# A change to a kernel

A Trainium2 kernel in raw Bass. Each change is traced through the code before it is run; then its result is given, and at the end why.

## The inputs

The reference program's inputs, by name, type and shape:

~~~text
L0_attn_x: float32 [8, 1024, 256]
L0_attn_w_qkv: float32 [768, 256]
L0_attn_w_proj: float32 [256, 256]
L0_attn_b_proj: float32 [256]
L0_ffn_gate_w: float32 [16, 256]
L0_ffn_gate_b: float32 [16]
L0_ffn_We1: float32 [16, 256, 128]
L0_ffn_be1: float32 [16, 128]
L0_ffn_We2: float32 [16, 128, 256]
L0_ffn_be2: float32 [16, 256]
L0_ffn_We3: float32 [16, 256, 128]
L0_ffn_be3: float32 [16, 128]
L0_ffn_ws1: float32 [256, 256]
L0_ffn_bs1: float32 [256]
L0_ffn_ws2: float32 [256, 256]
L0_ffn_bs2: float32 [256]
L0_ffn_ws3: float32 [256, 256]
L0_ffn_bs3: float32 [256]
~~~

## The kernel

This version passes the check below. Parts that the changes do not touch are left out, as marked.

~~~python
from contextlib import ExitStack
import numpy as np
import concourse.bass as bass
from concourse import mybir
FP32, BF16 = mybir.dt.float32, mybir.dt.bfloat16
I32, U32 = mybir.dt.int32, mybir.dt.uint32
ALU, ACT, AX = mybir.AluOpType, mybir.ActivationFunctionType, mybir.AxisListType
P = 128
BATCHES, SEQ, C = 8, 1024, 256
TOKENS = BATCHES * SEQ
NT = SEQ // P
KC = C // P
E, GROUPS, INTER = 16, 4, 128
PER_GROUP = E // GROUPS
SHARED = 2 * INTER
HALF = SEQ // 2
HEADS, HD = 16, 16
# ... lines 18 to 24 stand in the diff
SPARE_TILES = TILES - 2 * TOKENS // P
XG_ROWS = SPARE + SPARE_TILES * P
TQ = P * 2
# ... lines 28 to 34 stand in the diff
    def __init__(self, k, q=0, n=4):
        self.k, self.q, self.n = k, q, n
    def __add__(self, d):
        return At(self.k + d, self.q, self.n)
    def times(self, m, d=0):
        if isinstance(self.q, int):
            return m * (self.n * self.q + self.k) + d
        return self.q * (m * self.n) + (m * self.k + d)
    def slot(self, n):
        return self.k % n
    def turn(self, n, m, d=0):
        if isinstance(self.q, int):
            return m * ((self.n * self.q + self.k) // n) + d
        return self.q * (m * (self.n // n)) + (m * (self.k // n) + d)
def wait(eng, sem, count):
    if not isinstance(count, int) or count > 0:
        eng.wait_ge(sem, count)
def apart(eng, passed):
    eng.sem_inc(passed, 1)
class Chain:
    def __init__(self, eng, sem, base=0, passed=None):
        self.eng, self.sem, self.base, self.n, self.passed = eng, sem, base, 0, passed
    def did(self, ins):
        self.n += 1
        ins.then_inc(self.sem, 1)
    def settle(self):
        self.eng.wait_ge(self.sem, self.base + self.n)
        if self.passed is not None:
            apart(self.eng, self.passed)
    def then(self, ins):
        self.did(ins)
        self.settle()
def allocate(nc, ctx):
    m = Names()
    def sb(name, shape, dt=FP32):
        return ctx.enter_context(nc.sbuf_tensor(name, shape, dt))
# ... lines 71 to 79 stand in the diff
    m.ws3 = sb("ws3", [P, KC, SHARED])
# ... lines 81 to 85 left out
    m.ident = sb("ident", [P, P])
    m.ones3 = sb("ones3", [P, P], BF16)
    m.ones_b = sb("ones_b", [P, P], BF16)
    m.before = sb("before", [P, P], BF16)
    m.rev = sb("rev", [P, E])
    m.earlier = sb("earlier", [P, GROUPS, GROUPS])
    m.region0 = sb("region0", [P, E])
    m.part = sb("part", [P, 1])
    m.tile_no = sb("tile_no", [P, 2])
# ... lines 95 to 97 left out
    m.pad = sb("pad", [P, ROW])
    m.rows = sb("rows", [P, 2 * NT * ROW])
    m.xnT = sb("xnT", [P, KC, SEQ])
    m.work = sb("work", [P, 4 * HALF])
# ... lines 102 to 111 left out
    m.rr = sb("rr", [P, 2, NT])
# ... lines 113 to 116 left out
    m.pr = sb("pr", [P, NT, E])
    m.sc = sb("sc", [P, NT, E])
    m.ms = sb("ms", [P, NT, E])
# ... lines 120 to 127 stand in the diff
    m.mn = sb("mn", [P, NT * GROUPS, 1])
# ... lines 129 to 131 left out
    m.gt = sb("gt", [P, NT, GROUPS, GROUPS])
# ... lines 133 to 139 stand in the diff
    m.carry = sb("carry", [P, E])
# ... lines 141 to 149 left out
    m.tabr = sb("tabr", [P, 2])
# ... lines 151 to 160 stand in the diff
    m.v_sb = sb("v_sb", [P, 2, KC, P + 1])
# ... lines 162 to 168 stand in the diff
    m.yl = m.rows[:, 0:2 * NT * C].rearrange("p (k n) -> p k n", k=2)
    m.yl2 = m.w13[:, 0:2 * NT * C].rearrange("p (k n) -> p k n", k=2)
# ... lines 171 to 184 stand in the diff
    m.passed = sem("waits_passed")
    made, loaded, split, bounced, zeroed = (sem(n) for n in (
        "setup_pool_steps", "bias_loaded", "bias_split", "bias_bounced", "rows_zeroed"))
    chain_s = sem("setup_dve_steps")
# ... lines 189 to 206 stand in the diff
                          d.x.rearrange("b (p j) c -> b p (j c)", p=P)[0]).then_inc(m.x_in, 16)
            for dst, src in m.loads:
                act.dma_start(dst, src).then_inc(m.weights_in, 16)
        @block.vector
# ... lines 211 to 217 stand in the diff
            nc.vector.tensor_copy(parts[:, 1], bias_r).then_inc(split, 1)
            dve.wait_ge(split, 2)
            ch.then(nc.vector.tensor_tensor(bias_f, bias_r, parts[:, 1], ALU.subtract))
            nc.vector.tensor_copy(parts[:, 2], bias_f).then_inc(split, 1)
# ... lines 222 to 224 left out
        def _(pool):
            ch = Chain(pool, made)
            small = dict(allow_small_or_imprecise_dtypes=True)
            ch.did(nc.gpsimd.memset(m.ident[:], 0.0))
            ch.did(nc.gpsimd.memset(m.ones3[:], 0.0))
            ch.did(nc.gpsimd.memset(m.before[:], 0.0))
            ch.did(nc.gpsimd.memset(m.earlier[:], 0.0))
            ch.did(nc.gpsimd.memset(m.head_mask[:], 1.0))
# ... lines 233 to 238 stand in the diff
            ch.did(nc.gpsimd.iota(m.tile_no[:], [[P, 2]], base=0, channel_multiplier=1, **small))
            ch.settle()
            ch.did(nc.gpsimd.affine_select(out=m.ident[:], in_=m.ident[:], compare_op=ALU.not_equal, fill=1.0,
                                           base=0, pattern=[[-1, P]], channel_multiplier=1))
            ch.did(nc.gpsimd.affine_select(out=m.ones3[:], in_=m.ones3[:], compare_op=ALU.is_ge, fill=1.0,
                                           base=-3, pattern=[[0, P]], channel_multiplier=1))
            ch.did(nc.gpsimd.affine_select(out=m.before[:], in_=m.before[:], compare_op=ALU.is_ge, fill=1.0,
                                           base=0, pattern=[[-1, P]], channel_multiplier=1))
            ch.did(nc.gpsimd.affine_select(out=m.earlier[:], in_=m.earlier[:], compare_op=ALU.is_ge, fill=1.0,
                                           base=0, pattern=[[-1, GROUPS], [1, GROUPS]], channel_multiplier=0))
            hm = m.head_mask[:].rearrange("p (h d) -> p h d", d=HD)
            ch.did(nc.gpsimd.affine_select(out=hm, in_=hm, compare_op=ALU.is_ge, fill=0.0, base=0,
# ... lines 251 to 258 stand in the diff
            ch.did(nc.gpsimd.affine_select(out=m.head_of[:], in_=m.head_of[:], compare_op=ALU.is_ge, fill=0.0,
# ... lines 260 to 266 stand in the diff
    s.rstd_ready = sem(f"rstd_ready{layer}")
# ... lines 268 to 281 left out
    s.y_added = sem(f"y_added{layer}")
# ... lines 283 to 290 stand in the diff
    s.meta_steps = sem(f"meta_steps{layer}")
    s.meta_written = sem(f"meta_written{layer}")
    scattered = [sem(f"scattered{layer}_{h}") for h in range(2)]
    padded = sem(f"padded{layer}")
    if layer == 0:
        x_in, weights_in, loads = m.x_in, m.weights_in, m.loads
        later_in, spare_out = sem("later_weights_in"), sem("spare_out")
    xT_ps, logits_ps, rank_ps = m.bank[0:2], m.bank[2], m.bank[3]
    h1_ps, h3_ps = m.bank[4:6], m.bank[6:8]
    y_ps = [logits_ps[:, C:2 * C], rank_ps[:, C:2 * C]]
    logits = logits_ps[:, 0:NT * E].rearrange("p (i e) -> p i e", e=E)
    ranks = rank_ps[:, 0:(NT + 1) * E].rearrange("p (i e) -> p i e", e=E)
    def batches(eng, body):
        body(At(0, n=2))
        body(At(1, n=2))
# ... lines 306 to 309 left out
        body(At(BATCHES - 1, n=2))
    def is_last(b):
# ... lines 312 to 318 stand in the diff
            with sp.Fori(1, BATCHES) as b:
                sp.dma_start(m.xres[:, bass.ds(b, 1), :, :].rearrange("p b j c -> p (b j c)"),
                             xv[bass.ds(b, 1)].rearrange("b p n -> (b p) n")).then_inc(x_in, 16)
                sp.wait_ge(x_in, b * 16 + 16)
                apart(sp, m.passed)
            for dst, src in later:
                sp.dma_start(dst, src).then_inc(later_in, 16)
            for i in range(SPARE_TILES):
                sp.dma_start(d.xg[SPARE + i * P:SPARE + (i + 1) * P, :], m.pad[:]).then_inc(spare_out, 16)
# ... lines 328 to 331 left out
        def _(sp):
# ... lines 333 to 342 left out
        def _(pe):
            def transpose(b, g):
                pe.wait_ge(s.xn_ready, b.times(1, 1))
                for c in range(KC):
                    n = g * KC + c
                    wait(pe, s.xT_copied, b.times(4, n - 1))
                    for j in range(4):
                        last = nc.tensor.transpose(xT_ps[n % 2][:, j * P:(j + 1) * P],
                                                   m.xs[b.slot(2)][:, 4 * g + j, c * P:(c + 1) * P], m.ident[:])
                    last.then_inc(s.xT_ready, 1)
            def gate(b):
                pe.wait_ge(s.xT_copied, b.times(4, 4))
                wait(pe, s.y_added, b.times(NT, -1))
                for i in range(NT):
                    for c in range(KC):
                        last = nc.tensor.matmul(logits_ps[:, i * E:(i + 1) * E], m.xnT[:, c, i * P:(i + 1) * P],
                                                m.gate_w[:, c, :], start=c == 0, stop=c == KC - 1)
                last.then_inc(s.logits_ready, 1)
            def up(b, u):
                g, mi = divmod(u, 2)
                wait(pe, s.gated_ready, b.times(4, u - 1))
                for ws, bank, ready in ((m.ws1, h1_ps[mi], s.h1_ready), (m.ws3, h3_ps[mi], s.h3_ready)):
                    for c in range(KC):
                        last = nc.tensor.matmul(bank[:], ws[:, c, mi * P:(mi + 1) * P],
                                                m.xnT[:, c, g * HALF:(g + 1) * HALF],
                                                start=c == 0, stop=c == KC - 1)
                    last.then_inc(ready, 1)
            def down(b, g, tiles=range(NT // 2)):
                pe.wait_ge(s.gated_ready, b.times(4, 2 * g + 2))
                pe.wait_ge(s.shift_ready, b.times(1, 1))
                for t in tiles:
                    if t == 1:
                        wait(pe, s.rank_read, b.times(1, 1 if g or is_last(b) else 0))
                    wait(pe, s.y_added, b.times(NT, 4 * g + t - 1))
# ... lines 377 to 383 stand in the diff
                wait(pe, s.rank_read, b.times(1))
                wait(pe, s.y_added, b.times(NT, 0 if is_last(b) else 4))
# ... lines 386 to 400 left out
            transpose(At(0, n=2), 0)
# ... lines 402 to 408 stand in the diff
                up(b, 2)
# ... lines 410 to 419 left out
                down(b, 1, range(0, 2))
# ... lines 421 to 433 stand in the diff
                act.wait_ge(s.rstd_ready, b.times(1, 1))
# ... lines 435 to 444 left out
            def silu(b, u):
                mi = u % 2
                act.wait_ge(s.h1_ready, b.times(4, u + 1))
                nc.scalar.activation(m.silu[:, mi, :], h1_ps[mi][:], ACT.Silu,
                                     bias=m.bs1[:, mi:mi + 1]).then_inc(s.silu_ready, 1)
# ... lines 450 to 466 left out
        def _(dve):
# ... lines 468 to 536 left out
            def second(b, ch):
                ch.then(nc.vector.scalar_tensor_tensor(
                    m.ms2[:].rearrange("p i e -> p (i e)"), m.chosen[:, 0].rearrange("p i e -> p (i e)"), -3e38,
                    m.ms[:].rearrange("p i e -> p (i e)"), ALU.mult, ALU.add))
# ... lines 541 to 551 stand in the diff
                ch.then(TT(m.pos[:], ranks[:, 0:NT, :], per_expert(m.carry), ALU.add))
                TT(m.carry[:], m.carry[:], ranks[:, NT, :], ALU.add).then_inc(s.rank_read, 1)
# ... lines 554 to 560 stand in the diff
            def table(ch):
# ... lines 562 to 567 left out
                a, b_, step = m.nt, m.inc_a, 1
                while step < E:
                    ch.did(nc.vector.tensor_copy(b_[:, 0:step], a[:, 0:step]))
                    ch.then(TT(b_[:, step:], a[:, step:], a[:, 0:E - step], ALU.add))
                    a, b_, step = b_, (m.inc_b if b_ is m.inc_a else m.inc_a), 2 * step
# ... lines 573 to 580 left out
                nc.vector.scalar_tensor_tensor(m.tabf[:, 2:4], m.tile_no[:], float(P), m.first[:], ALU.mult,
                                               ALU.add).then_inc(s.table_ready, 1)
            def table_rows(ch):
# ... lines 584 to 591 stand in the diff
                wait(dve, s.meta_written, b.times(1))
# ... lines 593 to 637 left out
            nc.vector.tensor_copy(m.carry[:], m.region0[:])
# ... lines 639 to 646 stand in the diff
                pool.wait_ge(s.stats_ready, b.times(1, 1))
                wait(pool, scattered[b.slot(2)], b.turn(2, 16 * 2 * NT))
# ... lines 649 to 652 left out
                nc.gpsimd.tensor_scalar(m.nmr[:], m.mr[:], -1.0, None, ALU.mult).then_inc(s.rstd_ready, 1)
            def body(b):
# ... lines 655 to 657 left out
                xs = m.xs[b.slot(2)]
                pool.wait_ge(s.xn_ready, b.times(1, 1))
# ... lines 660 to 669 stand in the diff
                for k in range(2):
                    for i in range(NT):
                        nc.gpsimd.indirect_dma_start(
                            out=d.xg, out_offset=bass.IndirectOffsetOnAxis(ap=m.slots[:, b.slot(2), k, i:i + 1], axis=0),
                            in_=xs[:, i, :], in_offset=None).then_inc(scattered[b.slot(2)], 16)
            small = dict(allow_small_or_imprecise_dtypes=True)
# ... lines 676 to 678 left out
            for h in range(2):
                pool.wait_ge(scattered[h], 16 * NT * BATCHES)
def routed_stage(nc, m, d, sem, layer):
# ... lines 682 to 820 stand in the diff
    s = Names()
    s.routed_in = sem("routed_in")
    s.combined = sem("combined")
# ... lines 824 to 843 left out
    xT_ps, kv_ps, ctx_ps, q_ps = (m.bank[2 * n:2 * n + 2] for n in range(4))
    out_ps, oT_ps, proj_ps = kv_ps, ctx_ps, q_ps
    xn = m.xn
    W = P + CH
    def batches(eng, body):
        body(At(0, n=1))
# ... lines 850 to 854 left out
    with nc.Block() as block:
# ... lines 856 to 858 left out
            def load(b):
                wait(sp, s.combined, b.times(1))
                sp.dma_start(m.yl, yv[bass.ds(b.times(1), 1)].rearrange("b p k n -> (b p) k n")
                             ).then_inc(s.routed_in, 16)
            batches(sp, load)
        @block.tensor
        def _(pe):
            def transpose(b):
                pe.wait_ge(s.a_xn_ready, b.times(1, 1))
                for n in range(4):
                    g, c = divmod(n, KC)
                    wait(pe, s.a_xT_copied, b.times(4, n - 1))
                    for j in range(4):
                        last = nc.tensor.transpose(xT_ps[n % 2][:, j * P:(j + 1) * P],
                                                   xn[:, 4 * g + j, c * P:(c + 1) * P], m.ident[:])
                    last.then_inc(s.a_xT_ready, 1)
# ... lines 875 to 904 left out
            def transpose_out(b, i):
                pe.wait_ge(s.out_scaled, b.times(NT, i + 1))
                wait(pe, s.oT_copied, b.times(NT, i - 1))
# ... lines 908 to 911 left out
            def project(b, i):
                pe.wait_ge(s.oT_copied, b.times(NT, i + 1))
                wait(pe, s.proj_added, b.times(NT, i - 1))
# ... lines 915 to 921 stand in the diff
# ... lines 922 to 941 left out
        def _(act):
# ... lines 943 to 955 left out
            def body(b):
# ... lines 957 to 974 left out
                for i in range(NT):
                    act.wait_ge(s.oT_ready, b.times(NT, i + 1))
                    wait(act, s.proj_ready, b.times(NT, i - 1))
                    nc.scalar.copy(m.oT[:, i % 2, :], oT_ps[i % 2][:, 0:C]).then_inc(s.oT_copied, 1)
# ... lines 979 to 983 left out
        def _(dve):
# ... lines 985 to 994 stand in the diff
                    last = nc.vector.bn_stats(
                        m.stat[:, i, :], m.xres[:, bass.ds(b.times(1), 1), i, :].rearrange("p b c -> p (b c)"))
                ch.did(last)
                ch.settle()
                wait(dve, s.a_rstd_ready, b.times(1))
# ... lines 1000 to 1049 left out
def final_stage(nc, m, d, sem):
    routed_in = [sem(f"f_routed_in{h}") for h in range(2)]
    added, stored, steps_s = sem("f_added"), sem("f_stored"), sem("f_steps")
    buf = [m.yl, m.yl2]
    def batches(eng, body):
        body(At(0, n=2))
        body(At(1, n=2))
# ... lines 1057 to 1059 left out
    with nc.Block() as block:
        @block.sync
        def _(sp):
            yv = d.yt.rearrange("(k b p j) c -> b p k (j c)", k=2, b=BATCHES, p=P)
            def load(b):
                wait(sp, added, b.times(1, -1))
                sp.dma_start(buf[b.slot(2)], yv[bass.ds(b.times(1), 1)].rearrange("b p k n -> (b p) k n")
                             ).then_inc(routed_in[b.slot(2)], 16)
            batches(sp, load)
# ... lines 1069 to 1079 stand in the diff
            ov = d.out.rearrange("b (p j) c -> b p (j c)", p=P)
            def store(b):
                act.wait_ge(added, b.times(1, 1))
# ... lines 1083 to 1086 left out
            act.wait_ge(stored, 16 * BATCHES)
def build(nc, drams):
# ... lines 1089 to 1092 left out
    d.w13 = drams["w13"]
    d.w2 = drams["w2"]
# ... lines 1095 to 1101 left out
    d.be13 = drams["be13"]
    d.biases = drams["biases"]
# ... lines 1104 to 1110 stand in the diff
            return ctx.enter_context(nc.semaphore(name))
# ... lines 1112 to 1125 left out
    w13 = np.concatenate([a[f + "We1"], a[f + "We3"]], axis=2)
# ... lines 1127 to 1153 left out
~~~

## The check

Each version is built for the chip and then run in the instruction-level simulator with its race detector on. The run must end, and the outputs must be finite and agree with the reference within bounds. A version can fail by a data race, a semaphore race, a deadlock, NaN or inf, wrong values, a read of memory that it has not written, or a refusal by the build. The simulator fills memory that was never written with NaN and refuses most reads of bytes that still belong to an earlier tile.

## Change 1, to the kernel above

~~~diff
--- before.py
+++ after.py
@@ -18,7 +18,7 @@
 CH = P // HD
 LN_EPS = 1e-5
 EPS = float(np.finfo(np.float32).eps)
-ROW = C + 5
+ROW = C + 2
 REGION = TOKENS + P
 TILES = 2 * TOKENS // P + E
 SPARE = E * REGION
@@ -28,7 +28,12 @@
 BE2, BS2 = 0, E * C
 BPROJ = BS2 + C
 NBIAS = BPROJ + C
+NROWS = 2 * C + E * C
+RBS2, RBPROJ, RBE13 = 0, C, 2 * C
+QUAD = 32
 SLOTS = 8
+PAIRS = TILES // 2
+PAIR_SLOTS = SLOTS // 2
 class Names:
     pass
 class At:
@@ -71,9 +76,11 @@
     m.xres = sb("xres", [P, BATCHES, NT, C])
     m.w13 = sb("w13", [P, E * KC * 2 * INTER])
     m.w2 = sb("w2", [P, E * C])
-    m.b13 = sb("b13", [P, 2 * INTER])
-    m.tile_b13 = sb("tile_b13", [P, 2, TILES])
-    m.bias_rows = sb("bias_rows", [P, NBIAS], BF16)
+    m.be2 = sb("be2", [P, E * C])
+    m.bias_rows = sb("bias_rows", [P, RBE13], BF16)
+    m.bias13 = sb("bias13", [P, C], BF16)
+    m.expert_row = sb("expert_row", [P, 1])
+    m.is_expert = sb("is_expert", [P, TILES], BF16)
     m.gate_w = sb("gate_w", [P, KC, E])
     m.gate_b = sb("gate_b", [P, E])
     m.ws1 = sb("ws1", [P, KC, SHARED])
@@ -120,8 +127,9 @@
     m.e1 = sb("e1", [P, NT, E])
     m.ms2 = sb("ms2", [P, NT, E])
     m.pos = sb("pos", [P, NT, E])
-    m.chosen = sb("chosen", [P, 2, NT, E])
-    m.prod = sb("prod", [P, 2, NT, E])
+    m.picks = sb("picks", [P, 2 * 2 * NT * E])
+    m.chosen = m.picks[:, 0:2 * NT * E].rearrange("p (k i e) -> p k i e", k=2, i=NT)
+    m.prod = m.picks[:, 2 * NT * E:4 * NT * E].rearrange("p (k i e) -> p k i e", k=2, i=NT)
     m.hi = sb("hi", [P, NT * GROUPS, 2])
     m.lo = sb("lo", [P, NT * GROUPS, 2])
     m.t1 = sb("t1", [P, NT * GROUPS, 1])
@@ -133,7 +141,7 @@
     m.eq = sb("eq", [P, NT, GROUPS, GROUPS])
     m.rk = sb("rk", [P, NT, GROUPS])
     m.cap = sb("cap", [P, NT * GROUPS])
-    m.weight = sb("weight", [P, 2, NT])
+    m.half_w = sb("half_w", [P, BATCHES, 2, NT])
     m.slot_f = sb("slot_f", [P, 2, NT])
     m.slots = sb("slots", [P, 2, 2, NT], U32)
     m.sel = sb("sel", [P, NT + 1, E], BF16)
@@ -151,10 +159,7 @@
     m.first = sb("first", [P, 2])
     m.pad_to = sb("pad_to", [P, E], I32)
     m.expert_of = sb("expert_of", [P, TILES])
-    m.is_expert = sb("is_expert", [P, TILES])
-    m.rf = sb("rf", [P, SLOTS, 2])
-    m.rw0 = sb("rw0", [P, SLOTS])
-    m.rw = sb("rw", [P, SLOTS])
+    m.rf = sb("rf", [P, SLOTS])
     m.rdest = sb("rdest", [P, SLOTS], U32)
     m.xn = sb("xn", [P, NT, C])
     m.k_sb = sb("k_sb", [P, 2, C])
@@ -162,7 +167,7 @@
     m.mix = sb("mix", [P, KC, P + CH])
     m.den = sb("den", [P, 2, KC, CH])
     m.z = sb("z", [P, 2, KC, CH])
-    m.o_sb = sb("o_sb", [P, 2, C])
+    m.o_sb = m.picks[:, :].rearrange("p (k c) -> p k c", k=2)
     m.oT = sb("oT", [P, 2, C])
     m.bank = [ctx.enter_context(nc.psum_tensor(f"bank{i}", [P, 512], FP32)) for i in range(8)]
     m.xs = [m.rows[:, h * NT * ROW:(h + 1) * NT * ROW].rearrange("p (i r) -> p i r", i=NT) for h in range(2)]
@@ -171,14 +176,14 @@
     def part(at, n, width):
         return m.rows[:, at:at + n * width].rearrange("p (n w) -> p n w", n=n)
     m.rin = part(0, SLOTS, ROW)
-    m.rT = part(SLOTS * ROW, 2, C)
-    m.rsilu = part(SLOTS * ROW + 2 * C, 2, P)
-    m.rgT = part(SLOTS * ROW + 2 * C + 2 * P, 2, P)
-    m.rw13 = part(SLOTS * ROW + 2 * C + 4 * P, 2, KC * C)
+    m.rgT = part(SLOTS * ROW, 2, 2 * P)
+    m.rT = m.work[:, 0:4 * C].rearrange("p (k n) -> p k n", k=2)
+    m.rsilu = m.work[:, 4 * C:4 * C + 4 * P].rearrange("p (k n) -> p k n", k=2)
+    m.rg = m.work[:, 4 * C + 4 * P:4 * C + 8 * P].rearrange("p (k n) -> p k n", k=2)
     m.ry = m.xn
     m.table = m.xnT[0:1, 0, 0:2 * TQ].bitcast(I32)
     m.gT = m.work[:, :].rearrange("p (g m n) -> p g m n", g=2, m=2)
-    m.silu = sb("silu", [P, 2, HALF])
+    m.silu = m.xn[:, 0:2 * HALF // C, :].rearrange("p i c -> p (i c)").rearrange("p (m n) -> p m n", m=2)
     m.qT = m.work[:, :].rearrange("p (m n) -> p m n", m=2)
     return m
 def setup_stage(nc, m, d, sem):
@@ -189,18 +194,28 @@
     m.bias_placed, m.x_in, m.weights_in = sem("bias_placed"), sem("x_in"), sem("ffn_weights_in")
     m.loads = [(m.gate_w[:], d.gate_w), (m.gate_b[:], d.gate_b), (m.ws1[:], d.ws1), (m.ws3[:], d.ws3),
                (m.ws2[:], d.ws2), (m.bs1[:], d.bs1), (m.bs3[:], d.bs3)]
-    nb = NBIAS // P
+    nb = NROWS // P
+    split_at = 2 * C // P
     bias_f, bias_r = m.xn[:, 0, 0:nb], m.xn[:, 1, 0:nb]
     parts = m.xn[:, 2, :].bitcast(BF16)[:, 0:3 * nb].rearrange("p (k n) -> p k n", k=3)
     with nc.Block() as block:
         @block.sync
         def _(sp):
-            sp.dma_start(bias_f, d.biases.rearrange("(p f) -> p f", p=P)).then_inc(loaded, 16)
+            sp.dma_start(bias_f[:, 0:split_at],
+                         d.biases[BS2:BS2 + 2 * C].rearrange("(p f) -> p f", p=P)).then_inc(loaded, 16)
+            sp.dma_start(bias_f[:, split_at:nb],
+                         d.be13.rearrange("e n -> (e n)").rearrange("(p f) -> p f", p=P)).then_inc(loaded, 16)
             sp.wait_ge(split, 3)
-            sp.dma_start(d.bias_parts.rearrange("k (p f) -> p k f", p=P), parts).then_inc(bounced, 16)
-            sp.wait_ge(bounced, 16)
-            sp.wait_ge(zeroed, 1)
-            sp.dma_start(m.bias_rows[0:3, :], d.bias_parts).then_inc(m.bias_placed, 16)
+            sp.dma_start(d.bias_parts[:, 0:RBE13].rearrange("k (p f) -> p k f", p=P),
+                         parts[:, :, 0:split_at]).then_inc(bounced, 16)
+            sp.dma_start(d.bias_parts[:, RBE13:NROWS].rearrange("k (p f) -> p k f", p=P),
+                         parts[:, :, split_at:nb]).then_inc(bounced, 16)
+            sp.wait_ge(bounced, 32)
+            sp.wait_ge(zeroed, 2)
+            sp.dma_start(m.bias_rows[0:3, :], d.bias_parts[:, 0:RBE13]).then_inc(m.bias_placed, 16)
+            for k in range(3):
+                sp.dma_start(m.bias13[k * QUAD:k * QUAD + E, :],
+                             d.bias_parts[k, RBE13:NROWS].rearrange("(e n) -> e n", e=E)).then_inc(m.bias_placed, 16)
         @block.scalar
         def _(act):
             act.dma_start(m.xres[:, 0, :, :].rearrange("p j c -> p (j c)"),
@@ -211,7 +226,8 @@
         def _(dve):
             ch = Chain(dve, chain_s)
             nc.vector.memset(m.bias_rows[:, :].bitcast(U32), 0).then_inc(zeroed, 1)
-            dve.wait_ge(loaded, 16)
+            nc.vector.memset(m.bias13[:, :].bitcast(U32), 0).then_inc(zeroed, 1)
+            dve.wait_ge(loaded, 32)
             nc.vector.tensor_copy(parts[:, 0], bias_f).then_inc(split, 1)
             dve.wait_ge(split, 1)
             ch.then(nc.vector.tensor_tensor(bias_r, bias_f, parts[:, 0], ALU.subtract))
@@ -233,6 +249,7 @@
             ch.did(nc.gpsimd.memset(m.minus_half[:], -0.5))
             ch.did(nc.gpsimd.memset(m.head_of[:], 1.0))
             ch.did(nc.gpsimd.memset(m.pad[:], 0.0))
+            ch.did(nc.gpsimd.memset(m.expert_row[:], -1.0))
             ch.did(nc.gpsimd.iota(m.rev[:], [[-1, E]], base=E, channel_multiplier=0, **small))
             ch.did(nc.gpsimd.iota(m.region0[:], [[REGION, E]], base=0, channel_multiplier=0, **small))
             ch.did(nc.gpsimd.iota(m.part[:], [[1, 1]], base=0, channel_multiplier=1, **small))
@@ -251,8 +268,13 @@
                                            pattern=[[-HD, CH], [0, HD]], channel_multiplier=1))
             ch.did(nc.gpsimd.affine_select(out=m.head_of[:], in_=m.head_of[:], compare_op=ALU.is_ge, fill=0.0,
                                            base=0, pattern=[[-HD, CH]], channel_multiplier=1))
+            for k in range(3):
+                ch.settle()
+                ch.did(nc.gpsimd.iota(m.expert_row[k * QUAD:k * QUAD + E, :], [[1, 1]], base=0, channel_multiplier=1,
+                                      **small))
+            ch.settle()
             ch.did(nc.gpsimd.memset(m.pad[:, C:C + 1], float(2 * TOKENS)))
-            ch.did(nc.gpsimd.memset(m.pad[:, C + 1:C + 3], -1.0))
+            ch.did(nc.gpsimd.memset(m.pad[:, C + 1:C + 2], -1.0))
             ch.settle()
             ch.did(nc.gpsimd.affine_select(out=hm, in_=hm, compare_op=ALU.is_ge, fill=0.0, base=HD - 1,
                                            pattern=[[HD, CH], [0, HD]], channel_multiplier=-1))
@@ -260,7 +282,7 @@
                                            base=HD - 1, pattern=[[HD, CH]], channel_multiplier=-1))
             ch.settle()
 ROUTE_STEPS = 36
-META_STEPS = 6
+META_STEPS = 5
 def ffn_route_stage(nc, m, d, sem, layer):
     s = Names()
     s.stats_ready = sem(f"stats_ready{layer}")
@@ -283,8 +305,6 @@
     s.weights_ready = sem(f"weights_ready{layer}")
     s.slots_ready = sem(f"slots_ready{layer}")
     s.pads_ready = sem(f"pads_ready{layer}")
-    s.is_expert_ready = sem(f"is_expert_ready{layer}")
-    s.tile_b13_ready = sem(f"tile_b13_ready{layer}")
     s.rows_ready = sem(f"rows_ready{layer}")
     s.table_ready = sem(f"table_ready{layer}")
     s.route_steps = sem(f"route_steps{layer}")
@@ -312,7 +332,7 @@
         return isinstance(b.q, int) and b.k == BATCHES - 1
     with nc.Block() as block:
         later = ((m.w13[:], d.w13), (m.w2[:], d.w2), (m.w_qkv[:], d.w_qkv), (m.w_proj[:], d.w_proj),
-                 (m.b13[0:E, :], d.be13))
+                 (m.be2[:], d.biases[BE2:BE2 + E * C].rearrange("(o n) -> o n", o=1).to_broadcast([P, E * C])))
         def load_all(sp):
             xv = d.x.rearrange("b (p j) c -> b p (j c)", p=P)
             sp.wait_ge(x_in, 16)
@@ -377,7 +397,7 @@
                     for mi in range(KC):
                         nc.tensor.matmul(y_ps[t % 2], m.gT[:, g, mi, t * P:(t + 1) * P],
                                          m.ws2[:, mi, :], start=mi == 0, stop=False)
-                    nc.tensor.matmul(y_ps[t % 2], m.ones3[:], m.bias_rows[:, BS2:BS2 + C],
+                    nc.tensor.matmul(y_ps[t % 2], m.ones3[:], m.bias_rows[:, RBS2:RBS2 + C],
                                      start=False, stop=True).then_inc(s.y_ready, 1)
             def rank(b):
                 pe.wait_ge(s.sel_ready, b.times(1, 1))
@@ -402,7 +422,7 @@
             transpose(At(0, n=2), 1)
             def body(b):
                 if layer == 0 and isinstance(b.q, int) and b.k == 0:
-                    pe.wait_ge(m.bias_placed, 16)
+                    pe.wait_ge(m.bias_placed, 64)
                 gate(b)
                 up(b, 0)
                 up(b, 1)
@@ -421,13 +441,6 @@
                 transpose(b + 1, 1)
                 down(b, 1, range(2, 4))
             batches(pe, body)
-            if layer == 0:
-                pe.wait_ge(later_in, 16 * len(later))
-            pe.wait_ge(s.is_expert_ready, 1)
-            for n in range(2):
-                last = nc.tensor.matmul(xT_ps[1][:, n * TILES:(n + 1) * TILES], m.b13[0:E, n * INTER:(n + 1) * INTER],
-                                        m.is_expert[0:E, :], start=True, stop=True)
-            last.then_inc(s.tile_b13_ready, 1)
         @block.scalar
         def _(act):
             def normalise(b):
@@ -541,11 +554,14 @@
                 choose(ch, m.ms2[:], m.m2, 1)
                 TT(m.sel[:, 0:NT, :], m.chosen[:, 0], m.chosen[:, 1], ALU.add).then_inc(s.sel_ready, 1)
             def weights(b, ch):
-                flat = m.prod[:].rearrange("p k i e -> p (k i) e")
+                flat = m.prod.rearrange("p k i e -> p (k i) e")
                 for k in range(2):
-                    last = TT(m.prod[:, k], m.chosen[:, k], m.pr[:], ALU.mult)
+                    last = nc.vector.scalar_tensor_tensor(
+                        m.prod[:, k].rearrange("p i e -> p (i e)"), m.chosen[:, k].rearrange("p i e -> p (i e)"), 0.5,
+                        m.pr[:].rearrange("p i e -> p (i e)"), ALU.mult, ALU.mult)
                 ch.then(last)
-                TR(m.weight[:].rearrange("p k i -> p (k i)"), flat, AX.X, ALU.add).then_inc(s.weights_ready, 1)
+                TR(m.half_w[:, bass.ds(b.times(1), 1)].rearrange("p b k i -> p (b k i)"), flat, AX.X,
+                   ALU.add).then_inc(s.weights_ready, 1)
             def slots(b, ch):
                 dve.wait_ge(s.rank_ready, b.times(1, 1))
                 dve.wait_ge(s.weights_ready, b.times(1, 1))
@@ -554,7 +570,7 @@
                 for k in range(2):
                     last = TT(m.prod[:, k], m.chosen[:, k], m.pos[:], ALU.mult)
                 ch.then(last)
-                ch.then(TR(m.slot_f[:].rearrange("p k i -> p (k i)"), m.prod[:].rearrange("p k i e -> p (k i) e"),
+                ch.then(TR(m.slot_f[:].rearrange("p k i -> p (k i)"), m.prod.rearrange("p k i e -> p (k i) e"),
                            AX.X, ALU.add))
                 nc.vector.tensor_copy(m.slots[:, b.slot(2)], m.slot_f[:]).then_inc(s.slots_ready, 1)
                 dve.wait_ge(s.rank_read, b.times(1, 1))
@@ -584,8 +600,8 @@
                 dve.wait_ge(s.rows_ready, 1)
                 nc.vector.tensor_copy(m.table, xT_ps[0][0:1, :])
                 ch.then(nc.vector.tensor_scalar(m.expert_of[:], xT_ps[0][:, 0:TILES], 1.0 / C, None, ALU.mult))
-                nc.vector.tensor_tensor(m.is_expert[:], m.expert_of[:], m.tile_no[:, 0:1].to_broadcast([P, TILES]),
-                                        ALU.is_equal).then_inc(s.is_expert_ready, 1)
+                nc.vector.tensor_tensor(m.is_expert[:], m.expert_of[:],
+                                        m.expert_row[:, 0:1].to_broadcast([P, TILES]), ALU.is_equal)
             def last_batch(b, ch):
                 group_ranks(ch)
                 group_caps(ch)
@@ -639,8 +655,6 @@
             ch.then(stats(At(0, n=2), range(NT)))
             aggregate()
             batches(dve, body)
-            dve.wait_ge(s.tile_b13_ready, 1)
-            nc.vector.tensor_copy(m.tile_b13[:].rearrange("p n t -> p (n t)"), xT_ps[1][:, 0:2 * TILES])
         @block.gpsimd
         def _(pool):
             def rstd(b, ch):
@@ -660,10 +674,8 @@
                 pool.wait_ge(s.weights_ready, b.times(1, 1))
                 apart(pool, m.passed)
                 ch.did(nc.gpsimd.tensor_copy(xs[:, :, C:C + 1], m.tok[:].rearrange("p (i o) -> p i o", o=1)))
-                ch.did(nc.gpsimd.tensor_scalar(xs[:, :, C + 1:C + 3], m.rr[:].rearrange("p k i -> p i k"),
+                ch.then(nc.gpsimd.tensor_scalar(xs[:, :, C + 1:C + 2], m.rr[:, 1:2].rearrange("p k i -> p i k"),
                                                -1.0, float(E), ALU.mult, ALU.add))
-                ch.then(nc.gpsimd.tensor_scalar(xs[:, :, C + 3:C + 5], m.weight[:].rearrange("p k i -> p i k"),
-                                                0.5, None, ALU.mult))
                 nc.gpsimd.tensor_scalar(m.tok[:], m.tok[:], float(SEQ), None, ALU.add).then_inc(s.meta_written, 1)
                 pool.wait_ge(s.slots_ready, b.times(1, 1))
                 apart(pool, m.passed)
@@ -682,139 +694,161 @@
     s = Names()
     s.rT_ready = sem(f"rT_ready{layer}")
     s.rT_copied = sem(f"rT_copied{layer}")
-    s.rw13_copied = sem(f"rw13_copied{layer}")
     s.rh_ready = sem(f"rh_ready{layer}")
     s.rsilu_ready = sem(f"rsilu_ready{layer}")
     s.rgated_ready = sem(f"rgated_ready{layer}")
+    s.rgT_ready = sem(f"rgT_ready{layer}")
+    s.rgT_copied = sem(f"rgT_copied{layer}")
     s.ry_ready = sem(f"ry_ready{layer}")
-    s.ry_scaled = sem(f"ry_scaled{layer}")
-    s.rmeta_ready = sem(f"rmeta_ready{layer}")
-    s.rmeta_steps = sem(f"rmeta_steps{layer}")
+    s.ry_biased = sem(f"ry_biased{layer}")
+    s.rflag_ready = sem(f"rflag_ready{layer}")
+    s.rdest_ready = sem(f"rdest_ready{layer}")
     rows_in = [sem(f"rows_in{layer}_{n}") for n in range(SLOTS)]
     rows_out = [sem(f"rows_out{layer}_{n}") for n in range(SLOTS)]
-    rT_ps, h_ps, y_ps = (m.bank[2 * n:2 * n + 2] for n in range(3))
-    def steps(eng, step):
-        for t in range(-1, TILES + 1):
-            step(At(t))
-    def experts_of(eng):
-        def weights_at(t):
-            _, (loaded,) = nc.values_load_multi_w_load_instructions(
-                m.table[0:1, t.k:t.k + 1], engines=(eng.engine,), min_val=0, max_val=(E - 1) * C,
-                skip_runtime_bounds_check_because="the table's making bounds them")
-            return loaded
-        return weights_at
-    def real(t):
-        return 0 <= t.k < TILES
+    rT_ps, h_ps, gT_ps, y_ps = (m.bank[2 * n:2 * n + 2] for n in range(4))
+    def real(p):
+        return 0 <= p < PAIRS
+    def experts_of(eng, p):
+        _, loaded = nc.values_load_multi_w_load_instructions(
+            m.table[0:1, 2 * p:2 * p + 2], engines=(eng.engine,), min_val=0, max_val=(E - 1) * C,
+            skip_runtime_bounds_check_because="the table's making bounds them")
+        return loaded
+    def tile_of(p, k):
+        return (2 * p + k) % SLOTS
+    def turn_of(p):
+        return 16 * (p // PAIR_SLOTS)
     with nc.Block() as block:
         @block.sync
         def _(sp):
-            def load(t):
-                wait(sp, s.rT_ready, t.times(1, 1 - SLOTS))
-                wait(sp, s.rmeta_ready, t.times(1, 1 - SLOTS))
+            for p in range(PAIRS):
+                wait(sp, s.rT_ready, p + 1 - PAIR_SLOTS)
+                wait(sp, s.rdest_ready, p + 1 - PAIR_SLOTS)
                 apart(sp, m.passed)
-                row = sp.value_load(m.table[0:1, bass.ds(t.times(1, TQ), 1)], min_val=0, max_val=XG_ROWS - P)
-                sp.dma_start(m.rin[:, t.slot(SLOTS), :], d.xg[bass.ds(row, P), :]).then_inc(rows_in[t.slot(SLOTS)], 16)
-            steps(sp, lambda t: load(t) if real(t) else None)
+                _, rows = nc.values_load_multi_w_load_instructions(
+                    m.table[0:1, TQ + 2 * p:TQ + 2 * p + 2], engines=(sp.engine,), min_val=0, max_val=XG_ROWS - P,
+                    skip_runtime_bounds_check_because="the table's making bounds them")
+                for k in range(2):
+                    sp.dma_start(m.rin[:, tile_of(p, k), :],
+                                 d.xg[bass.ds(rows[k], P), :]).then_inc(rows_in[tile_of(p, k)], 16)
         @block.tensor
         def _(pe):
-            weights_at = experts_of(pe)
-            def step(t):
-                a = t + 1
-                if real(a):
-                    pe.wait_ge(rows_in[a.slot(SLOTS)], a.turn(SLOTS, 16, 16))
-                    wait(pe, s.rT_copied, a.times(1, -1))
+            def transpose(p):
+                wait(pe, s.rT_copied, p - 1)
+                for k in range(2):
+                    pe.wait_ge(rows_in[tile_of(p, k)], turn_of(p) + 16)
                     for c in range(KC):
-                        last = nc.tensor.transpose(rT_ps[a.slot(2)][:, c * P:(c + 1) * P],
-                                                   m.rin[:, a.slot(SLOTS), c * P:(c + 1) * P], m.ident[:])
-                    last.then_inc(s.rT_ready, 1)
-                if real(t):
-                    pe.wait_ge(s.rw13_copied, t.times(1, 1))
-                    pe.wait_ge(s.rT_copied, t.times(1, 1))
-                    wait(pe, s.rgated_ready, t.times(1, -1))
-                    for n in range(2):
-                        for c in range(KC):
-                            last = nc.tensor.matmul(h_ps[t.slot(2)][:, n * P:(n + 1) * P],
-                                                    m.rw13[:, t.slot(2), c * C + n * INTER:c * C + (n + 1) * INTER],
-                                                    m.rT[:, t.slot(2), c * P:(c + 1) * P],
-                                                    start=c == 0, stop=c == KC - 1)
-                    last.then_inc(s.rh_ready, 1)
-                y = t + -1
-                if real(y):
-                    e = weights_at(y)
-                    pe.wait_ge(s.rgated_ready, y.times(1, 1))
-                    wait(pe, s.ry_scaled, y.times(1, -1))
-                    nc.tensor.matmul(y_ps[y.slot(2)][:, 0:C], m.rgT[:, y.slot(2), :],
-                                     m.w2[:, bass.ds(e, C)], start=True, stop=False)
-                    nc.tensor.matmul(y_ps[y.slot(2)][:, 0:C], m.ones3[:],
-                                     m.bias_rows[:, BE2:BE2 + E * C][:, bass.ds(e, C)],
-                                     start=False, stop=True).then_inc(s.ry_ready, 1)
-            steps(pe, step)
+                        last = nc.tensor.transpose(rT_ps[p % 2][:, (2 * k + c) * P:(2 * k + c + 1) * P],
+                                                   m.rin[:, tile_of(p, k), c * P:(c + 1) * P], m.ident[:])
+                last.then_inc(s.rT_ready, 1)
+            def transpose_gated(p):
+                pe.wait_ge(s.rgated_ready, p + 1)
+                wait(pe, s.rgT_copied, p - 1)
+                for k in range(2):
+                    last = nc.tensor.transpose(gT_ps[p % 2][:, k * P:(k + 1) * P],
+                                               m.rg[:, p % 2, k * P:(k + 1) * P], m.ident[:])
+                last.then_inc(s.rgT_ready, 1)
+            def up(p, experts):
+                pe.wait_ge(s.rT_copied, p + 1)
+                wait(pe, s.rgated_ready, p - 1)
+                for k in range(2):
+                    h = h_ps[p % 2][:, k * C:(k + 1) * C]
+                    for c in range(KC):
+                        w = m.w13[:, c * E * C:(c + 1) * E * C]
+                        nc.tensor.matmul(h, m.rT[:, p % 2, (2 * k + c) * P:(2 * k + c + 1) * P],
+                                         w[:, bass.ds(experts[k], C)], start=c == 0, stop=False)
+                    last = nc.tensor.matmul(h, m.is_expert[:, 2 * p + k:2 * p + k + 1].to_broadcast([P, P]), m.bias13[:],
+                                            start=False, stop=True)
+                last.then_inc(s.rh_ready, 1)
+            def down(p, experts):
+                pe.wait_ge(s.rgT_copied, p + 1)
+                wait(pe, s.ry_biased, 2 * (p - 1))
+                for k in range(2):
+                    last = nc.tensor.matmul(y_ps[p % 2][:, k * C:(k + 1) * C], m.rgT[:, p % 2, k * P:(k + 1) * P],
+                                            m.w2[:, bass.ds(experts[k], C)], start=True, stop=True)
+                last.then_inc(s.ry_ready, 1)
+            experts = {0: experts_of(pe, 0)}
+            for p in range(-1, PAIRS + 1):
+                if real(p + 1):
+                    transpose(p + 1)
+                if real(p - 1):
+                    transpose_gated(p - 1)
+                if real(p):
+                    up(p, experts[p])
+                if real(p + 1) and p >= 0:
+                    experts[p + 1] = experts_of(pe, p + 1)
+                if real(p - 1):
+                    down(p - 1, experts[p - 1])
         @block.scalar
         def _(act):
-            weights_at = experts_of(act)
-            w13 = m.w13[:].rearrange("p (c n) -> p c n", c=KC)
-            def step(t):
-                a = t + 1
-                if real(a):
-                    act.wait_ge(s.rT_ready, a.times(1, 1))
-                    wait(act, s.rh_ready, a.times(1, -1))
-                    nc.scalar.copy(m.rT[:, a.slot(2), :], rT_ps[a.slot(2)][:, 0:C]).then_inc(s.rT_copied, 1)
-                if real(a):
-                    nc.scalar.copy(m.rw13[:, a.slot(2), :].rearrange("p (c n) -> p c n", c=KC),
-                                   w13[:, :, bass.ds(weights_at(a), C)]).then_inc(s.rw13_copied, 1)
-                if real(t):
-                    act.wait_ge(s.rh_ready, t.times(1, 1))
-                    wait(act, s.rgated_ready, t.times(1, -1))
-                    nc.scalar.activation(m.rsilu[:, t.slot(2), :], h_ps[t.slot(2)][:, 0:P], ACT.Silu,
-                                         bias=m.tile_b13[:, 0, bass.ds(t.times(1), 1)]).then_inc(s.rsilu_ready, 1)
-            steps(act, step)
+            def copy_rT(p):
+                act.wait_ge(s.rT_ready, p + 1)
+                wait(act, s.rh_ready, p - 1)
+                nc.scalar.copy(m.rT[:, p % 2, :], rT_ps[p % 2][:]).then_inc(s.rT_copied, 1)
+            def copy_gT(p):
+                act.wait_ge(s.rgT_ready, p + 1)
+                wait(act, s.ry_ready, p - 1)
+                nc.scalar.copy(m.rgT[:, p % 2, :], gT_ps[p % 2][:, 0:2 * P]).then_inc(s.rgT_copied, 1)
+            def silu(p):
+                act.wait_ge(s.rh_ready, p + 1)
+                wait(act, s.rgated_ready, p - 1)
+                nc.scalar.activation(m.rsilu[:, p % 2, :].rearrange("p (k n) -> p k n", k=2),
+                                     h_ps[p % 2][:].rearrange("p (k u n) -> p k u n", k=2, u=2)[:, :, 0, :],
+                                     ACT.Silu).then_inc(s.rsilu_ready, 1)
+            for p in range(-1, PAIRS + 1):
+                if real(p + 1):
+                    copy_rT(p + 1)
+                if real(p - 1):
+                    copy_gT(p - 1)
+                if real(p):
+                    silu(p)
         @block.vector
         def _(dve):
-            def step(t):
-                a, y = t + 1, t + -1
-                n = a.slot(SLOTS)
-                r, flag = m.rin[:, n, :], m.rf[:, n, :]
-                ch = Chain(dve, s.rmeta_steps, a.times(2))
-                if real(a):
-                    dve.wait_ge(rows_in[n], a.turn(SLOTS, 16, 16))
-                    wait(dve, rows_out[n], a.turn(SLOTS, 16))
-                    ch.did(nc.vector.tensor_tensor(flag, r[:, C + 1:C + 3],
-                                                   m.expert_of[:, bass.ds(a.times(1), 1)].to_broadcast([P, 2]),
-                                                   ALU.is_equal))
-                if real(t):
-                    dve.wait_ge(s.rsilu_ready, t.times(1, 1))
-                    wait(dve, s.ry_ready, t.times(1, -1))
-                    nc.vector.scalar_tensor_tensor(
-                        m.rgT[:, t.slot(2), :], h_ps[t.slot(2)][:, P:2 * P], m.tile_b13[:, 1, bass.ds(t.times(1), 1)],
-                        m.rsilu[:, t.slot(2), :], ALU.add, ALU.mult).then_inc(s.rgated_ready, 1)
-                if real(a):
-                    ch.settle()
-                    nc.vector.tensor_scalar(m.rdest[:, n:n + 1], flag[:, 1:2], float(TOKENS), r[:, C:C + 1],
-                                            ALU.mult, ALU.add)
-                    ch.did(nc.vector.tensor_scalar(m.rw0[:, n:n + 1], flag[:, 0:1], r[:, C + 3:C + 4], None, ALU.mult))
-                if real(y):
-                    dve.wait_ge(s.ry_ready, y.times(1, 1))
-                    dve.wait_ge(s.rmeta_ready, y.times(1, 1))
-                    wait(dve, rows_out[y.slot(SLOTS)], y.turn(SLOTS, 16))
-                    nc.vector.tensor_scalar(m.ry[:, y.slot(SLOTS), :], y_ps[y.slot(2)][:, 0:C],
-                                            m.rw[:, y.slot(SLOTS):y.slot(SLOTS) + 1], None,
-                                            ALU.mult).then_inc(s.ry_scaled, 1)
-                if real(a):
-                    ch.settle()
-                    nc.vector.scalar_tensor_tensor(m.rw[:, n:n + 1], flag[:, 1:2], r[:, C + 4:C + 5],
-                                                   m.rw0[:, n:n + 1], ALU.mult, ALU.add).then_inc(s.rmeta_ready, 1)
-            steps(dve, step)
+            def places(p):
+                at = tile_of(p, 0)
+                rows = m.rin[:, at:at + 2, :]
+                for k in range(2):
+                    dve.wait_ge(rows_in[at + k], turn_of(p) + 16)
+                    wait(dve, rows_out[at + k], turn_of(p))
+                nc.vector.tensor_tensor(m.rf[:, at:at + 2].rearrange("p (k o) -> p k o", o=1), rows[:, :, C + 1:C + 2],
+                                        m.expert_of[:, 2 * p:2 * p + 2].rearrange("p (k o) -> p k o", o=1),
+                                        ALU.is_equal).then_inc(s.rflag_ready, 1)
+                dve.wait_ge(s.rflag_ready, p + 1)
+                nc.vector.scalar_tensor_tensor(m.rdest[:, at:at + 2].rearrange("p (k o) -> p k o", o=1),
+                                               m.rf[:, at:at + 2].rearrange("p (k o) -> p k o", o=1), float(TOKENS),
+                                               rows[:, :, C:C + 1], ALU.mult, ALU.add).then_inc(s.rdest_ready, 1)
+            def gate(p):
+                dve.wait_ge(s.rsilu_ready, p + 1)
+                wait(dve, s.rgT_ready, p - 1)
+                h = h_ps[p % 2][:].rearrange("p (k u n) -> p k u n", k=2, u=2)
+                nc.vector.tensor_tensor(m.rg[:, p % 2, :].rearrange("p (k n) -> p k n", k=2), h[:, :, 1, :],
+                                        m.rsilu[:, p % 2, :].rearrange("p (k n) -> p k n", k=2),
+                                        ALU.mult).then_inc(s.rgated_ready, 1)
+            def add_bias(p, experts):
+                for k in range(2):
+                    n = tile_of(p, k)
+                    dve.wait_ge(s.ry_ready, p + 1)
+                    wait(dve, rows_out[n], turn_of(p))
+                    nc.vector.tensor_tensor(m.ry[:, n, :], y_ps[p % 2][:, k * C:(k + 1) * C],
+                                            m.be2[:, bass.ds(experts[k], C)], ALU.add).then_inc(s.ry_biased, 1)
+            for p in range(-1, PAIRS + 2):
+                if real(p - 2):
+                    add_bias(p - 2, experts_of(dve, p - 2))
+                if real(p + 1):
+                    places(p + 1)
+                if real(p):
+                    gate(p)
         @block.gpsimd
         def _(pool):
-            def scatter(y):
-                pool.wait_ge(s.ry_scaled, y.times(1, 1))
-                pool.wait_ge(s.rmeta_ready, y.times(1, 1))
-                apart(pool, m.passed)
-                nc.gpsimd.indirect_dma_start(
-                    out=d.yt, out_offset=bass.IndirectOffsetOnAxis(ap=m.rdest[:, y.slot(SLOTS):y.slot(SLOTS) + 1], axis=0),
-                    in_=m.ry[:, y.slot(SLOTS), :], in_offset=None,
-                    bounds_check=2 * TOKENS - 1, oob_is_err=False).then_inc(rows_out[y.slot(SLOTS)], 16)
-            steps(pool, lambda t: scatter(t + -1) if real(t + -1) else None)
+            for p in range(PAIRS):
+                for k in range(2):
+                    n = tile_of(p, k)
+                    pool.wait_ge(s.ry_biased, 2 * p + k + 1)
+                    pool.wait_ge(s.rdest_ready, p + 1)
+                    apart(pool, m.passed)
+                    nc.gpsimd.indirect_dma_start(
+                        out=d.yt, out_offset=bass.IndirectOffsetOnAxis(ap=m.rdest[:, n:n + 1], axis=0),
+                        in_=m.ry[:, n, :], in_offset=None,
+                        bounds_check=2 * TOKENS - 1, oob_is_err=False).then_inc(rows_out[n], 16)
             for n in range(SLOTS):
                 pool.wait_ge(rows_out[n], 16 * (TILES // SLOTS))
 def attention_stage(nc, m, d, sem):
@@ -915,7 +949,7 @@
                 for c in range(KC):
                     nc.tensor.matmul(proj_ps[i % 2][:, 0:C], m.oT[:, i % 2, c * P:(c + 1) * P], m.w_proj[:, c, :],
                                      start=c == 0, stop=False)
-                nc.tensor.matmul(proj_ps[i % 2][:, 0:C], m.ones3[:], m.bias_rows[:, BPROJ:BPROJ + C],
+                nc.tensor.matmul(proj_ps[i % 2][:, 0:C], m.ones3[:], m.bias_rows[:, RBPROJ:RBPROJ + C],
                                  start=False, stop=True).then_inc(s.proj_ready, 1)
             def body(b):
                 pe.wait_ge(s.a_xT_copied, b.times(4, 4))
@@ -985,10 +1019,17 @@
             STEPS = 2 + 2 * NT
             TT = nc.vector.tensor_tensor
             def combine(b, ch):
-                x = m.xres[:, bass.ds(b.times(1), 1), :, :].rearrange("p b i c -> p (b i c)")
                 dve.wait_ge(s.routed_in, b.times(16, 16))
-                ch.then(TT(x, x, m.yl[:, 0, :], ALU.add))
-                TT(x, x, m.yl[:, 1, :], ALU.add).then_inc(s.combined, 1)
+                for k in range(2):
+                    for i in range(NT):
+                        x = m.xres[:, bass.ds(b.times(1), 1), i, :].rearrange("p b c -> p (b c)")
+                        last = nc.vector.scalar_tensor_tensor(
+                            x, m.yl[:, k, i * C:(i + 1) * C],
+                            m.half_w[:, bass.ds(b.times(1), 1), k, i:i + 1].rearrange("p b o -> p (b o)"),
+                            x, ALU.mult, ALU.add)
+                    if k == 0:
+                        ch.then(last)
+                last.then_inc(s.combined, 1)
                 dve.wait_ge(s.combined, b.times(1, 1))
                 apart(dve, m.passed)
                 for i in range(NT):
@@ -1069,11 +1110,18 @@
         @block.vector
         def _(dve):
             def body(b):
-                x = m.xres[:, bass.ds(b.times(1), 1), :, :].rearrange("p b i c -> p (b i c)")
                 y = buf[b.slot(2)]
                 dve.wait_ge(routed_in[b.slot(2)], b.turn(2, 16, 16))
-                Chain(dve, steps_s, b.times(1)).then(nc.vector.tensor_tensor(x, x, y[:, 0, :], ALU.add))
-                nc.vector.tensor_tensor(x, x, y[:, 1, :], ALU.add).then_inc(added, 1)
+                for k in range(2):
+                    for i in range(NT):
+                        x = m.xres[:, bass.ds(b.times(1), 1), i, :].rearrange("p b c -> p (b c)")
+                        last = nc.vector.scalar_tensor_tensor(
+                            x, y[:, k, i * C:(i + 1) * C],
+                            m.half_w[:, bass.ds(b.times(1), 1), k, i:i + 1].rearrange("p b o -> p (b o)"),
+                            x, ALU.mult, ALU.add)
+                    if k == 0:
+                        Chain(dve, steps_s, b.times(1)).then(last)
+                last.then_inc(added, 1)
             batches(dve, body)
         @block.scalar
         def _(act):
@@ -1104,7 +1152,7 @@
     d.out = drams["out"]
     d.xg = nc.dram_tensor("expert_rows", (XG_ROWS, ROW), FP32, kind="Internal").ap()
     d.yt = nc.dram_tensor("routed_rows", (2 * TOKENS, C), FP32, kind="Internal").ap()
-    d.bias_parts = nc.dram_tensor("bias_parts", (3, NBIAS), BF16, kind="Internal").ap()
+    d.bias_parts = nc.dram_tensor("bias_parts", (3, NROWS), BF16, kind="Internal").ap()
     with ExitStack() as ctx:
         m = allocate(nc, ctx)
         def sem(name):
~~~

### Trace

1. Hunks in order.
- Constants: ROW 261 to 258; NROWS=4608, RBS2=0, RBPROJ=256, RBE13=512, PAIRS=72, PAIR_SLOTS=4.
- allocate: `be2`, `bias13`, `expert_row` and `half_w` are new. `is_expert` becomes BF16. `b13`, `tile_b13`, `rw` and `rw0` go. `chosen`, `prod` and `o_sb` share `picks`. `silu` moves onto `xn`. `rT` and `rsilu` move onto `work`, where `rg` is new.
- setup: two bias loads, two bounces, four placements, `zeroed` to 2, iotas for `expert_row`.
- route: META_STEPS 5, `later` loads `be2`, the PE tail and its `later_in` wait go, weights are halved and kept per batch, one flag column remains.
- routed: rewritten in pairs over banks 0-7.
- attention and final: the combine multiplies by `half_w`. `bias_parts` is now sized by `NROWS`, the same 4608.

2. SBUF growth. Added: be2 16384, bias13 512, expert_row 4, half_w 512-64=448, giving 17348. Removed: bias_rows 9216-1024=8192, tile_b13 1152, b13 1024, o_sb 2048, silu 4096, rows 192, pad 12, is_expert 288, rf 32, rw and rw0 64, giving 17100. Net is +248 bytes per partition. The total cannot be formed from the printed lines.

3. Do the views fit? `rows` has 4128 columns; `rin` uses 0:2064, `rgT` 2064:2576, and `yl` 4096. `work` has 2048: rT 0:1024, rsilu 1024:1536, rg 1536:2048. `silu` is 4*256=1024, viewed as 2x512. `picks` is 512 wide, as `o_sb` needs. All fit, with no overlap inside the routed block.

4. Bias setup. nb=36, split_at=4. The slice `d.biases[BS2:BS2 + 2 * C]` holds bs2, then bproj, matching RBS2 and RBPROJ. be13 gives 4096/128=32 columns. `loaded` reaches 32 only when both DMAs are full, and `bounced` likewise. The Trainium skill says only the full increment means that data landed, and each wait here is for the full total. Both memsets precede placement through `zeroed` 2. Four placements give 64, as `pe.wait_ge(m.bias_placed, 64)` asks.

5. Could `silu` on `xn` meet the setup's `parts`? Their reads end before `sp.wait_ge(bounced, 32)` passes, in the earlier block. The later DMAs read DRAM. Whether unseen normalise lines use `xn` cannot be read.

6. `expert_row`: memset -1, settle, then 0..15 at partitions 0, 32, 64, with a settle before each iota. Placements use rows `k * QUAD`. Partition starts are legal quadrant starts. The iota value must count from the slice start; the Trainium skill does not say. `is_expert` compares `expert_of` with this row, so column t is one-hot in three quadrants; other rows hold -1 against zeroed bias13. The product sums the three bf16 parts. `is_expert` has no increment, but neither does the neighbouring `m.table` copy; both are read only in the next block.

7. Removed PE tail. `pe.wait_ge(later_in, 16 * len(later))` is gone, and it covered w13, w2, w_qkv and w_proj as well as b13. Does another wait cover them and be2? Lines 328 to 331 follow the spare writes in the same `load_all`, and are left out. The spare writes need some completion wait there too. The printed lines cannot decide this, so it stays a risk and not a finding. The removed matmuls were the same-block users of `b13`, and no printed access in this block now needs the wait.

8. Metadata. One Pool chain step is removed and META_STEPS falls to 5. `xs[C+1]` takes `rr[:, 1:2]`, the second pick's expert. `rdest = flag * TOKENS + tok`, the flag comparing that column, is the former formula. Pad rows hold 2*TOKENS and -1, so they stay out of bounds and are dropped.

9. Weights. (chosen*0.5)*pr is reduced into `half_w[:, b]`. Combine computes yl*w+x; yl is `(h@w2)+be2` unscaled, algebraically the former result. The eight k=0 updates are followed by `ch.then(last)`; VectorE is strict FIFO and the last one is waited for before k=1 reads x. Two chain steps per combine remain, so STEPS holds.

10. Routed matmuls. w13 is cut as c*4096 plus e*256, columns W1 then W3. h is 256 columns per tile, two tiles filling one bank. Group k=0 ends with stop before k=1 starts; the second start clears bits and not data. The bias matmul's stationary is a [P,1] bf16 column broadcast with step 0, and its moving operand is bf16 too. rT is [channel, token], rgT is [inter, token]; orientations match.

11. Counts at p=0: negative or zero waits are skipped; transpose(0) needs rows_in 16. At p=5: turn_of=16, so rows_in is 32 on slots 2 and 3; rT_copied 4 frees bank 1 from pair 3; up needs rT_copied 6 and rgated 4; down needs ry_biased 8, both adds of pair 3. The load needs rT_ready 2 and rdest_ready 2, so pair 1 is fully consumed. `rg` needs rgT_ready 4; `rgT` needs ry_ready 4; `rT` needs rh_ready 4; `rsilu` needs rgated 4. Each frees its parity.

12. Bank conflicts? ScalarE reads h before VectorE, because gate waits rsilu_ready p+1. Banks 4,5 are read by ScalarE alone and 6,7 by VectorE alone; PE reuse of 6,7 is gated in step 11, and of 4,5 by `wait(pe, s.rgT_copied, p - 1)`. `ry` and `rdest` reuse at p=5 wait rows_out 16, the scatter of pair 1.

13. Deadlock? At step p VectorE runs add_bias(p-2), places(p+1), gate(p). places(p+1) needs the scatter of p-3, whose add ran at step p-1. add_bias(p-2) needs down(p-2), PE step p-1, which needs copy_gT(p-2), needing gate(p-2). PE transpose_gated(p-1) needs gate(p-1), an earlier VectorE step. ScalarE's copy_gT(p-1) needs only that transpose and down(p-3). No cycle appears.

14. Ends. PE and ScalarE reach p=72, so down(71) and copy_gT(71) run. VectorE reaches p=73, so add_bias(71) runs. Pool waits 16*18=288 per slot, and 144/8=18 scatters occur. Expert registers: pair p+1 is loaded after up(p) and before up(p+1).

15. Weighing: no certain fault appears. The riskiest new access is the next block's read of w13 and be2 after the removed `later_in` wait, which printed lines do not close; among the ring reuses the riskiest is y bank reuse, closed by `wait(pe, s.ry_biased, 2 * (p - 1))`. If it fails, a data race on the later weights is the likeliest form. The forecast is a pass.

Verdict before the run: it passes the check (chance of passing: 77 in 100).

### Result

The version passed the check. It also gave the right result on a Trainium2 chip.

## Why change 1 passed

A near version failed with a data race:

~~~text
RaceCondition: Serialization hazard (Pool instruction with Q7 core 2 writing SBUF partitions 32-47 then Pool instruction with Q7 core 0 writing SBUF partitions 32-47): the earlier instruction is Pool instruction #24 and engine Pool is only synchronized with Pool instructions through #18 when the current instruction issues; two Q7 cores both reading, or both writing, the same 16 SBUF partitions at the same time can corrupt data and hang the Pool engine (seen on trn2 hardware). Make the Pool engine wait for the earlier instruction's completion before it issues the current one.
Earlier instruction:
[cut]
~~~

From that version to this one:

~~~diff
--- before.py
+++ after.py
@@ -270,6 +270,8 @@
                                            base=0, pattern=[[-HD, CH]], channel_multiplier=1))
             for k in range(3):
+                ch.settle()
                 ch.did(nc.gpsimd.iota(m.expert_row[k * QUAD:k * QUAD + E, :], [[1, 1]], base=0, channel_multiplier=1,
                                       **small))
+            ch.settle()
             ch.did(nc.gpsimd.memset(m.pad[:, C:C + 1], float(2 * TOKENS)))
             ch.did(nc.gpsimd.memset(m.pad[:, C + 1:C + 2], -1.0))
@@ -762,7 +764,7 @@
                 wait(pe, s.ry_biased, 2 * (p - 1))
                 for k in range(2):
-                    nc.tensor.matmul(y_ps[p % 2][:, k * C:(k + 1) * C], m.rgT[:, p % 2, k * P:(k + 1) * P],
-                                     m.w2[:, bass.ds(experts[k], C)], start=True, stop=True
-                                     ).then_inc(s.ry_ready, 1)
+                    last = nc.tensor.matmul(y_ps[p % 2][:, k * C:(k + 1) * C], m.rgT[:, p % 2, k * P:(k + 1) * P],
+                                            m.w2[:, bass.ds(experts[k], C)], start=True, stop=True)
+                last.then_inc(s.ry_ready, 1)
             experts = {0: experts_of(pe, 0)}
             for p in range(-1, PAIRS + 1):
@@ -785,5 +787,5 @@
             def copy_gT(p):
                 act.wait_ge(s.rgT_ready, p + 1)
-                wait(act, s.ry_ready, 2 * (p - 1))
+                wait(act, s.ry_ready, p - 1)
                 nc.scalar.copy(m.rgT[:, p % 2, :], gT_ps[p % 2][:, 0:2 * P]).then_inc(s.rgT_copied, 1)
             def silu(p):
@@ -825,5 +827,5 @@
                 for k in range(2):
                     n = tile_of(p, k)
-                    dve.wait_ge(s.ry_ready, 2 * p + k + 1)
+                    dve.wait_ge(s.ry_ready, p + 1)
                     wait(dve, rows_out[n], turn_of(p))
                     nc.vector.tensor_tensor(m.ry[:, n, :], y_ps[p % 2][:, k * C:(k + 1) * C],
~~~

The easiest place to break is the new Pool loop over `expert_row[k * QUAD:k * QUAD + E, :]`. Pool's Q7 cores are counted from the operand's start partition. In the `iota` starting at partition 32, core 0 therefore writes partitions 32-47. In a full-width instruction core 2 writes them.

The Trainium skill's page "GPSIMD Engine Reference" says consecutive Pool instructions are no barrier between cores. The message adds that two cores writing the same 16 partitions at once can corrupt data and hang Pool; it speaks of partitions and not of tensors.

The near version had no settle in the loop. Its message has core 2, then core 0, on 32-47, with the earlier instruction #24 and Pool synchronized through #18. Six `affine_select` calls follow the previous `ch.settle()`, so #24 is likely the one on `head_of`, and the later one the k=1 `iota`. The message is cut before it names them.

In the passing version the `ch.settle()` at the head of the loop waits for all earlier Pool steps. The one after the loop separates core 0 on 64-79 (k=2) from core 4 in the full-width `pad` memset; dropping only that one was not run. The near diff also moves `ry_ready` to one increment per pair, which the message does not concern.

The trace in hindsight. The forecast was right. The recounts in steps 11 to 14 agree with the code, but the near version's failure turned on the Pool settles, which only step 6 touches. Step 6 saw "with a settle before each iota" but asked only about start partitions and values. It never asked which Q7 core serves partitions 32-47, and it left out the settle after the loop, so the risk shown by the near version was not closed. Step 7 rested on left-out lines for the removed `later_in` wait, and step 5 partly on unseen normalise lines. The pass settles both doubts for the check. The correct chip result agrees, but one run does not prove the absence of a race.

To carry over. When Pool instructions on a slice starting at partition 32 or 64 are added among full-width ones, map each operand's Q7 cores from its start partition. Check for a completion wait wherever different cores touch the same 16 partitions, before the first slice and after the last, even when the tensors differ.
